# A change to a kernel

A Trainium2 kernel in raw Bass. Each change is traced through the code before it is run; then its result is given, and at the end why.

## The inputs

From the reference program:

~~~python
kernel_name = 'mk_sandwich_d1_jaxref_r4_17c95f'
~~~

The reference program's inputs, by name, type and shape:

~~~text
L0_attn_hidden_states: float32 [2, 2048, 256]
L0_attn_Wq: float32 [256, 256]
L0_attn_bq: float32 [256]
L0_attn_Wk: float32 [256, 256]
L0_attn_bk: float32 [256]
L0_attn_Wv: float32 [256, 256]
L0_attn_bv: float32 [256]
L0_attn_Wo: float32 [768, 256]
L0_attn_bo: float32 [256]
L0_attn_Wg: float32 [256, 3]
L0_attn_bg: float32 [3]
L0_attn_Wc: float32 [1024, 256]
L0_attn_bc: float32 [256]
L0_attn_Ws: float32 [256, 1]
L0_attn_bs: float32 [1]
L0_ffn_wqkv: float32 [2, 256, 1536]
L0_ffn_q_scale: float32 [2, 64]
L0_ffn_k_scale: float32 [2, 64]
L0_ffn_wo: float32 [2, 512, 256]
L0_ffn_ln_g: float32 [2, 256]
L0_ffn_ln_b: float32 [2, 256]
L0_ffn_w1: float32 [2, 256, 1364]
L0_ffn_b1: float32 [2, 1364]
L0_ffn_w2: float32 [2, 682, 256]
L0_ffn_b2: float32 [2, 256]
~~~

## The kernel

This version passes the check below. Parts that the changes do not touch are left out, as marked.

~~~python
from contextlib import ExitStack
import numpy as np
import concourse.bass as bass
from concourse import mybir
ALU = mybir.AluOpType
ACT = mybir.ActivationFunctionType
F32 = mybir.dt.float32
F32R = mybir.dt.float32r
AX_X = mybir.AxisListType.X
P = 128
B, N, D = 2, 2048, 256
DC = D // P
NB = B * N // P
BPB = N // P
# ... lines 15 to 17 left out
GT = GB * P
RATIO, SEL, WIN = 4, 128, 64
NCOMP = N // RATIO
SCALE = 0.25
WK = WIN + WIN // 2
ROUNDS = SEL // 8
DEPTH, HEADS, DH = 2, 8, 64
INNER = HEADS * DH
QK_SCALE = 8.0
# ... lines 27 to 33 stand in the diff
SHARE = 3 * INNER // (NG // 2)
SPLITS = 4 + NG // 2
def hs_slot(t):
    return t + t // BPB
def build(nc, x0, Wq, bq, Wk, bk, Wv, bv, Wo, bo, Wg, bg, Wc, bc, Ws, bs,
          wqkv, q_scale, k_scale, wo, ln_g, ln_b, w1, b1, w2, b2, rope_base, out):
    with ExitStack() as ctx:
        base = [(nc.sbuf_base + 63) // 64 * 64]
        def place(name, shape, dt=F32):
            size = 4 * int(np.prod(shape[1:]))
            at = base[0]
            base[0] += (size + 31) // 32 * 32
            assert base[0] <= nc.sbuf_top, (name, base[0])
            return nc.alloc_sbuf_tensor_at(name, shape, dt, offset=at)
        def sem(name):
            return ctx.enter_context(nc.semaphore(name))
        x_sb = place("x_sb", [P, NB, D])
        hs_attn = place("hs_attn", [P, NB + B, P])
        hs_ffn = place("hs_ffn", [P, NB + B, P])
        ident = place("ident", [P, P])
        mask_tab = place("mask_tab", [P, 2, P])
        mask_odd = place("mask_odd", [P, 2, P])
        mask_even = place("mask_even", [P, 2, P])
        neg_half = place("neg_half", [P, 16])
        warm = place("warm", [P, 1])
        raw = place("raw", [P, 3, 1536])
        qk_sc = place("qk_sc", [P, 2, DH])
        zero = place("zero", [P, 1])
        stage0_base = base[0]
        rope_at = base[0]
        rope = place("rope", [P, BPB, 2, 2, DH])
        wqkv_at = base[0]
        wqkv_hi = place("wqkv_hi", [P, DC, 3 * INNER], F32R)
        wqkv_lo = place("wqkv_lo", [P, DC, 3 * INNER], F32R)
        wo_sb = place("wo_sb", [P, INNER // P, D])
# ... lines 69 to 72 left out
        sc_x = place("sc_x", [P, 2, 2, DH])
        ln_gb = place("ln_gb", [P, 2, DC])
        b1_sb = place("b1_sb", [P, 2, FC])
        b2_sb = place("b2_sb", [P, D])
        work_base = base[0]
        h_in = place("h_in", [P, DC, P])
        hT_hi = place("hT_hi", [P, DC, P], F32R)
# ... lines 80 to 89 stand in the diff
        neg_max = place("neg_max", [P, HEADS])
        psums = place("psums", [P, HEADS])
        pinv = place("pinv", [P, HEADS])
        pT = place("pT", [P, 2, 4 * P])
        oT = place("oT", [P, INNER // P, P])
# ... lines 95 to 165 left out
        c_max = place("c_max", [P, 4])
        sel_m = place("sel_m", [P, 2, P])
        cT = place("cT", [P, DC, B * NCOMP + B * P])
        bank = ctx.enter_context(nc.psum_tensor("bank", [P, 8, 512], F32))
        x1_dram = nc.dram_tensor("x1_scratch", [NB, P, D], F32, kind="Internal").ap()
# ... lines 171 to 176 stand in the diff
            eng.drain().then_inc(phase_done, 1)
        def await_phase(eng, n):
            eng.wait_ge(phase_done, 5 * n)
            settle(eng)
        def end_phase(eng, n):
# ... lines 182 to 262 left out
        kv_zero = sem("kv_zero")
        h_staged = sem("h_staged")
        mask_set = sem("mask_set")
        hT_ps = sem("hT_ps")
        hT_hi_ready = sem("hT_hi_ready")
        hT_lo_ready = sem("hT_lo_ready")
        qk_raw = [sem("q_raw"), sem("k_raw")]
        v_raw = sem("v_raw")
        squares = [sem("squares_q"), sem("squares_k")]
        rotated = [sem("rotated_q"), sem("rotated_k")]
        ss_ready = [sem("ss_ready_q"), sem("ss_ready_k")]
        ss_floor = [sem("ss_floor_q"), sem("ss_floor_k")]
        r_ready = [sem("r_ready_q"), sem("r_ready_k")]
        z_ready = [sem("z_ready_q"), sem("z_ready_k")]
# ... lines 277 to 291 stand in the diff
        ot_ready = sem("ot_ready")
        wo_ps = sem("wo_ps")
        x_attn = sem("x_attn")
        hs_ffn_moved = sem("hs_ffn_moved")
# ... lines 296 to 452 left out
        def _(pool):
# ... lines 454 to 502 left out
            def double_norm_scale(b):
# ... lines 504 to 516 left out
                pool.tensor_scalar(m_t[:, 4:5], m_t[:, 3:4], 1e-5, 4.0, ALU.add, ALU.mult).then_inc(m_step, 1)
                pool.wait_ge(m_step, 7 * b + 6)
                pool.tensor_tensor(m_t[:, 5:6], m_t[:, 4:5], neg_half[:, 0:1], ALU.pow).then_inc(m_step, 1)
                pool.wait_ge(m_step, 7 * b + 7)
                pool.tensor_tensor(m_scale[:], m_t[:, 5:6], m_t[:, 0:1], ALU.mult).then_inc(m_scaled, 1)
# ... lines 522 to 525 left out
            with pool.Fori(0, NB - 2) as b:
# ... lines 527 to 532 left out
            for lay in range(DEPTH):
                pool.wait_ge(small_loaded, 64 * (lay + 1))
                settle(pool)
                pool.tensor_scalar(sc_x[:, 0, 0], qk_sc[:, 0], -QK_SCALE, None, ALU.mult).then_inc(sc_made, 1)
                pool.tensor_copy(sc_x[:, 0, 1], qk_sc[:, 1]).then_inc(sc_made, 1)
                for i, s in ((0, QK_SCALE), (1, -1.0)):
                    pool.tensor_scalar(sc_x[:, 1, i, 0:32], qk_sc[:, i, 32:64], s, None, ALU.mult).then_inc(sc_made, 1)
                    pool.tensor_scalar(sc_x[:, 1, i, 32:64], qk_sc[:, i, 0:32], -s, None, ALU.mult).then_inc(sc_made, 1)
                pool.wait_ge(sc_made, 18 + 6 * (lay + 1))
                sn = pT[:].rearrange("p a (t k d) -> p (a t) k d", k=2, d=32)
                for i, h in ((0, 0), (0, 1), (1, 0)):
# ... lines 544 to 581 stand in the diff
                        pool.wait_ge(nT_full, 2 * n + c + 1)
                        pool.wait_ge(nT_hi, 2 * n + c + 1)
                        settle(pool)
                        pool.tensor_tensor(h_lo[:, half, c], h_full[:, c], h_hi[:, half, c], ALU.subtract).then_inc(nT_lo, 1)
                n0 = lay * (NG + 1)
                pool.wait_ge(split_hi, SPLITS * lay + DC + 2)
                settle(pool)
                pool.tensor_tensor(w1_lo[:, 1], raw[:, 1, 0:2 * HID], w1_hi[:, 1], ALU.subtract)
# ... lines 590 to 594 left out
                def last_sum(g, i, load):
                    pool.wait_ge(f_norm, (g + 1) * GB)
                    pool.wait_ge(f_x1_loaded[i], 16 * load)
                    settle(pool)
                    pool.tensor_tensor(f_y[:, i], f_y[:, i], f_x1[:, i], ALU.add).then_inc(f_sum, 1)
                def group(u, i, before):
# ... lines 601 to 604 left out
                    pool.tensor_tensor(x_sb[:, bass.ds(g * GB, GB), :], x_sb[:, bass.ds(g * GB, GB), :],
                                       b2_sb[:, None, :].broadcast_to([P, GB, D]), ALU.add).then_inc(b2_added, 1)
# ... lines 607 to 633 left out
        def _(act):
# ... lines 635 to 692 left out
            def win_exp(j):
                act.wait_ge(win_m, j + 1)
                act.activation(pw[:], pw[:], ACT.Exp, bias=w_max[:, 0:1], scale=-1.0,
# ... lines 696 to 701 left out
            with act.Fori(0, NB) as j:
                act.wait_ge(win_pt_ps, j + 1)
                act.activation(pTw[0:WK, :], bank[0:WK, 4, 0:P], ACT.Copy).then_inc(win_pt, 1)
                act.wait_ge(win_c_ps, j + 1)
                act.activation(cTw[:], bank[:, 5, 0:2 * P].rearrange("p (m q) -> p m q", m=DC), ACT.Copy).then_inc(win_c, 1)
                win_exp(j + 1)
                win_front(j + 2)
                win_qk(j + 2)
            end_phase(act, 3)
            act.wait_ge(raw_attn, 16)
            for c in range(DC):
# ... lines 713 to 779 stand in the diff
                for c in range(DC):
                    act.activation(w1_hi[:, c], raw[:, c, 0:2 * HID], ACT.Copy).then_inc(split_hi, 1)
                raw_w2 = raw[:, 2, :].rearrange("p (c n) -> p c n", n=D)
                act.activation(w2_hi[0:FW, 0:FC - 1], raw_w2[0:FW, 0:FC - 1], ACT.Copy).then_inc(split_hi, 1)
                act.activation(w2_hi[0:fw(FC - 1), FC - 1], raw_w2[0:fw(FC - 1), FC - 1], ACT.Copy).then_inc(split_hi, 1)
                await_phase(act, 5 + 4 * lay)
                def norm_hi(n, half):
                    for c in range(DC):
                        act.wait_ge(nT_ps, 1 + n + 1)
                        act.activation(h_hi[:, half, c], bank[:, 6 + c], ACT.Identity, bias=ln_gb[:, 1, c:c + 1],
                                       scale=ln_gb[:, 0, c:c + 1]).then_inc(nT_hi, 1)
# ... lines 791 to 794 left out
                with act.Fori(0, NG // 2) as u:
# ... lines 796 to 813 left out
        def _(pe):
# ... lines 815 to 927 left out
            def win_scores(j):
                pe.wait_ge(win_q, 4 * j + 4)
                pe.wait_ge(win_k, 2 * j + 2)
                for m in range(DC):
                    mm = pe.matmul(bank[:, 3, 0:WK], qTw[:, m].rearrange("p a b -> p (a b)"), kTw[:, m], start=(m == 0), stop=(m == DC - 1))
                mm.then_inc(win_s, 1)
# ... lines 934 to 938 left out
            with pe.Fori(0, NB) as j:
                pe.wait_ge(win_p, j + 1)
                pe.transpose(bank[0:WK, 4, 0:P], pw[:], ident[:]).then_inc(win_pt_ps, 1)
                win_values(j + 1, 0)
                pe.wait_ge(win_pt, j + 1)
                for m in range(DC):
                    mm = pe.matmul(bank[:, 5, m * P:(m + 1) * P], vw[0:WK, m * P:(m + 1) * P], pTw[0:WK, :], start=True, stop=True)
                mm.then_inc(win_c_ps, 1)
# ... lines 947 to 950 left out
                pe.wait_ge(win_add, 1 + j)
                for m in range(DC):
                    mm = pe.matmul(bank[:, 6, 0:D], cTw[:, m], wo3_sb[:, 2 * DC + m], start=(m == 0), stop=(m == DC - 1))
                mm.then_inc(win_o, 1)
# ... lines 955 to 1059 stand in the diff
                    for c in range(DC):
                        for i in range(GB):
                            tr = pe.transpose(bank[:, 6 + c, i * P:(i + 1) * P], hn[:, i, c * P:(c + 1) * P], ident[:])
                    tr.then_inc(nT_ps, 1)
                def up(k, j, half):
# ... lines 1065 to 1067 left out
                    for to, first, done in ((0, HID, g_ps), (2, 0, a_ps)):
                        if to == 2 and j >= 2:
                            pe.wait_ge(act_ready, FC * k + j - 1)
                        cols = slice(first + j * FW, first + j * FW + w)
                        for c in range(DC):
                            pe.matmul(bank[0:w, to + j % 2], w1_hi[:, c, cols], h_hi[:, half, c], start=(c == 0), stop=False)
                            pe.matmul(bank[0:w, to + j % 2], w1_lo[:, c, cols], h_hi[:, half, c], start=False, stop=False)
                            mm = pe.matmul(bank[0:w, to + j % 2], w1_hi[:, c, cols], h_lo[:, half, c], start=False, stop=(c == DC - 1))
                        mm.then_inc(done, 1)
# ... lines 1077 to 1106 left out
        def _(dve):
# ... lines 1108 to 1293 left out
            for c in range(DC):
                dve.wait_ge(split_hi, c + 1)
                dve.tensor_tensor(wqkv_lo[:, c], raw[:, c], wqkv_hi[:, c], ALU.subtract)
            for lay in range(DEPTH):
                dve.wait_ge(sc_made, 18 + 6 * (lay + 1))
                cs = raw[:, 2, 0:BPB * 64].rearrange("p (t k d) -> p t k d", t=BPB, k=2)
                for i in range(2):
                    for h in range(2):
                        dve.tensor_tensor(rope[:, :, 0, i, 32 * h:32 * h + 32], cs[:, :, i, :],
                                          sc_x[:, 0, i, 32 * h:32 * h + 32][:, None, :].broadcast_to([P, BPB, 32]), ALU.mult)
                sn = pT[:].rearrange("p a (t k d) -> p (a t) k d", k=2, d=32)
# ... lines 1305 to 1408 stand in the diff
                        t = g * GB + b
                        dve.bn_stats(bst[:, b, 0], x_sb[:, t, 0:P]).then_inc(n_stats, 1)
                        dve.bn_stats(bst[:, b, 1], hs_ffn[:, t + t // BPB, :]).then_inc(n_stats, 1)
                    dve.wait_ge(n_stats, 2 * GB * (n + 1))
                    settle(dve)
                    for b in range(GB):
                        dve.bn_aggr(mv[:, b], bst[:, b].rearrange("p a s -> p (a s)")).then_inc(n_aggr, 1)
                def norm_apply(n, g):
                    dve.wait_ge(n_rs, n + 1)
                    dve.wait_ge(nT_ps, 1 + n)
                    settle(dve)
                    for b in range(GB):
                        t = g * GB + b
                        for c, src in enumerate((x_sb[:, t, 0:P], hs_ffn[:, t + t // BPB, :])):
                            dve.tensor_scalar(hn[:, b, c * P:(c + 1) * P], src, mv[:, b, 0:1], rstd[:, b:b + 1],
                                              ALU.subtract, ALU.mult).then_inc(n_norm, 1)
                def norm_full(n):
                    dve.wait_ge(nT_lo, 1 + 2 * n)
                    for c in range(DC):
                        dve.wait_ge(nT_hi, 2 * n + c + 1)
                        dve.tensor_scalar(h_full[:, c], bank[:, 6 + c], ln_gb[:, 0, c:c + 1], ln_gb[:, 1, c:c + 1], ALU.mult, ALU.add).then_inc(nT_full, 1)
# ... lines 1430 to 1513 left out
    half = np.arange(0, DH, 2, dtype=np.float32)
# ... lines 1515 to 1518 left out
    scale = base[None, :] ** (((t - N // 2) / 64.0).astype(np.float64))[:, None]
# ... lines 1520 to 1537 left out
~~~

## The check

Each version is built for the chip and then run in the instruction-level simulator with its race detector on. The run must end, and the outputs must be finite and agree with the reference within bounds. A version can fail by a data race, a semaphore race, a deadlock, NaN or inf, wrong values, a read of memory that it has not written, or a refusal by the build. The simulator fills memory that was never written with NaN and refuses most reads of bytes that still belong to an earlier tile.

## Change 1, to the kernel above

~~~diff
--- before.py
+++ after.py
@@ -27,7 +27,7 @@
 HID = 682
 FC = 6
 FW = 114
-BIG = 1e30
+BIG = 1e25
 MARK = -3.4e38
 def fw(j):
     return min(FW, HID - j * FW)
@@ -80,10 +80,10 @@
         hT_lo = place("hT_lo", [P, DC, P], F32R)
         qk_cos = place("qk_cos", [P, 2, INNER])
         qk_sin = place("qk_sin", [P, 2, INNER])
-        qk_sq = qk_sin
+        qk_sq = place("qk_sq", [P, 2, INNER])
         sumsq = place("sumsq", [P, 2 * HEADS])
-        rnorm = place("rnorm", [P, 2 * HEADS])
-        qT = place("qT", [P, HEADS // 2, 2, P])
+        rnorm = place("rnorm", [P, 3 * HEADS])
+        qT = place("qT", [P, HEADS // 2, P])
         kT = place("kT", [P, HEADS // 2, 2, P])
         v_sb = place("v_sb", [P, 2, INNER])
         prob = place("prob", [P, HEADS, 2, P])
@@ -171,6 +171,18 @@
         consts_ready = sem("consts_ready")
         phase_done = sem("phase_done")
         waited = sem("waited")
+        HIDDEN = (2, 3, 1, 0, 5, 4, 7, 6)
+        EXPED = (2, 3, 0, 1, 4, 7, 5, 6)
+        INVERTED = (1, 0, 2, 3)
+        P_DVE = (2, 0, 4, 6)
+        P_ACT = (3, 1, 5, 7)
+        TURNED = (1, 0, 3, 2)
+        def nth(order, k, x):
+            return len(order) * k + order.index(x) + 1
+        def live(n, lag):
+            return type(n) is not int or 0 <= n - lag < NB
+        def follows(b, n):
+            return type(b) is not int or b >= n
         def settle(eng):
             eng.sem_inc(waited, 1)
         def arrive(eng):
@@ -277,15 +289,14 @@
         qk_ready = [sem("q_ready"), sem("k_ready")]
         qkT_ps = [sem("qT_ps"), sem("kT_ps")]
         kT_ready = sem("kT_ready")
-        q_even = sem("q_even")
-        q_odd = sem("q_odd")
+        qT_ready = sem("qT_ready")
         v_ready = sem("v_ready")
-        s_ready = sem("s_ready")
+        s_ready = [sem("s_ready_a"), sem("s_ready_b")]
         masked = sem("masked")
         exped = sem("exped")
         inverted = sem("inverted")
-        p_even = sem("p_even")
-        p_odd = sem("p_odd")
+        p_dve = sem("p_dve")
+        p_act = sem("p_act")
         pt_ps = sem("pt_ps")
         pt_ready = sem("pt_ready")
         pv_done = sem("pv_done")
@@ -544,38 +555,45 @@
                     pool.tensor_tensor(rope[:, :, 1, i, 32 * h:32 * h + 32], sn[:, :, i, :],
                                        sc_x[:, 1, i, 32 * h:32 * h + 32][:, None, :].broadcast_to([P, BPB, 32]), ALU.mult)
                 end_phase(pool, 4 + 4 * lay)
-                def stage_h(t):
-                    pool.tensor_copy(h_in[:, 0], x_sb[:, t, 0:P]).then_inc(h_staged, 1)
-                    pool.tensor_copy(h_in[:, 1], hs_attn[:, t + t // BPB, :]).then_inc(h_staged, 1)
-                def front(f):
-                    for which in range(2):
-                        part = slice(which * HEADS, (which + 1) * HEADS)
-                        pool.wait_ge(ss_floor[which], f + 1)
+                k0 = lay * NB
+                def stage_h(b):
+                    if follows(b, 1):
+                        pool.wait_ge(hT_ps, k0 + b)
                         settle(pool)
-                        pool.tensor_tensor(rnorm[:, part], sumsq[:, part], neg_half[:, part], ALU.pow).then_inc(r_ready[which], 1)
-                        if which == 0:
-                            pool.wait_ge(rotated[0], 2 * f + 2)
-                            pool.tensor_tensor(qk_cos[:, 0], qk_cos[:, 0], qk_sin[:, 0], ALU.add).then_inc(z_ready[0], 1)
-                f0 = lay * (NB + 1)
-                stage_h(0)
+                    pool.tensor_copy(h_in[:, 0], x_sb[:, b, 0:P]).then_inc(h_staged, 1)
+                    pool.tensor_copy(h_in[:, 1], hs_attn[:, b + b // BPB, :]).then_inc(h_staged, 1)
+                def root(b, which, part):
+                    pool.wait_ge(ss_floor[which], k0 + b + 1)
+                    settle(pool)
+                    pool.tensor_tensor(rnorm[:, part * HEADS:(part + 1) * HEADS], sumsq[:, which * HEADS:(which + 1) * HEADS],
+                                       neg_half[:, 0:HEADS], ALU.pow).then_inc(r_ready[which], 1)
+                def add_up(b, which):
+                    pool.wait_ge(rotated[which], 2 * (k0 + b) + 2)
+                    settle(pool)
+                    pool.tensor_tensor(qk_cos[:, which], qk_cos[:, which], qk_sin[:, which], ALU.add).then_inc(z_ready[which], 1)
+                def next_mask(b):
+                    pool.wait_ge(masked, nth(HIDDEN, k0 + b, 6))
+                    settle(pool)
+                    pool.tensor_copy(mask_even[:, 1], mask_tab[:, ((b // 2 + 1) % (BPB // 2) + (BPB // 2 - 1)) // (BPB // 2)]).then_inc(mask_set, 1)
+                def step(n, i):
+                    if live(n, 2):
+                        root(n - 2, 1, 2)
+                        add_up(n - 2, 1)
+                        add_up(n - 2, 0)
+                    if live(n, 0):
+                        stage_h(n)
+                    if i == 1 and live(n, 3) and live(n, 1):
+                        next_mask(n - 3)
+                    if live(n, 2):
+                        root(n - 2, 0, i)
                 pool.tensor_copy(mask_even[:, 1], mask_tab[:, 0]).then_inc(mask_set, 1)
-                front(f0)
-                for t in (1, 2):
-                    pool.wait_ge(hT_ps, f0 + lay + t)
-                    settle(pool)
-                    stage_h(t)
-                with pool.Fori(0, NB // 2) as u:
+                for n in range(4):
+                    step(n, n % 2)
+                with pool.Fori(2, NB // 2) as u:
                     for i in range(2):
-                        t = u * 2 + i
-                        front(f0 + t + 1)
-                        if i == 0:
-                            pool.wait_ge(masked, (lay * NB + t + 1) * HEADS + 2 * lay)
-                            settle(pool)
-                            pool.tensor_copy(mask_even[:, 1], mask_tab[:, ((u + 1) % (BPB // 2) + (BPB // 2 - 1)) // (BPB // 2)]).then_inc(mask_set, 1)
-                        pool.wait_ge(hT_ps, f0 + lay + t + 3)
-                        pool.wait_ge(x_attn, 1 + lay * NB + t)
-                        settle(pool)
-                        stage_h((t + 3) % NB)
+                        step(u * 2 + i, i)
+                for n in range(NB, NB + 4):
+                    step(n, n % 2)
                 end_phase(pool, 5 + 4 * lay)
                 def norm_lo(n, half):
                     for c in range(DC):
@@ -713,67 +731,90 @@
                 act.activation(wqkv_hi[:, c], raw[:, c], ACT.Copy).then_inc(split_hi, 1)
             for lay in range(DEPTH):
                 act.wait_ge(x_made, NB)
-                act.activation(qT[:], zero[:, 0:1, None, None].broadcast_to([P, HEADS // 2, 2, P]), ACT.Copy).then_inc(kv_zero, 1)
                 act.activation(kT[:, :, 1], zero[:, 0:1, None].broadcast_to([P, HEADS // 2, P]), ACT.Copy).then_inc(kv_zero, 1)
                 act.activation(v_sb[:, 1], zero[:].broadcast_to([P, INNER]), ACT.Copy).then_inc(kv_zero, 1)
                 end_phase(act, 4 + 4 * lay)
-                def hi(g):
-                    act.wait_ge(hT_ps, g + 1)
-                    act.activation(hT_hi[:], bank[:, 5, 0:2 * P].rearrange("p (c t) -> p c t", c=DC), ACT.Copy).then_inc(hT_hi_ready, 1)
-                def square(f, which):
-                    act.wait_ge(qk_raw[which], f + 1)
+                k0 = lay * NB
+                def hi(b):
+                    act.wait_ge(hT_ps, k0 + b + 1)
+                    act.activation(hT_hi[:], bank[:, 3, 0:2 * P].rearrange("p (c t) -> p c t", c=DC), ACT.Copy).then_inc(hT_hi_ready, 1)
+                def square(b, which):
+                    act.wait_ge(qk_raw[which], k0 + b + 1)
+                    if follows(b, 1):
+                        act.wait_ge(ss_ready[which], k0 + b)
                     act.activation(qk_sq[:, which], bank[:, which], ACT.Square).then_inc(squares[which], 1)
-                def q_out(f):
-                    act.wait_ge(qkT_ps[0], f + 1)
-                    act.activation(qT[DH:P, :, 1, :], bank[DH:P, 0].rearrange("p (c t) -> p c t", t=P), ACT.Copy).then_inc(q_odd, 1)
-                def v_out(f, half):
-                    act.wait_ge(v_raw, f + 1)
+                def q_out(b):
+                    act.wait_ge(qkT_ps[0], k0 + b + 1)
+                    act.activation(qT[:], bank[:, 0].rearrange("p (c t) -> p c t", t=P), ACT.Copy).then_inc(qT_ready, 1)
+                def k_out(b, half):
+                    act.wait_ge(qkT_ps[1], k0 + b + 1)
+                    act.activation(kT[:, :, half], bank[:, 1].rearrange("p (c t) -> p c t", t=P), ACT.Copy).then_inc(kT_ready, 1)
+                def v_out(b, half):
+                    act.wait_ge(v_raw, k0 + b + 1)
+                    if follows(b, 1):
+                        act.wait_ge(pv_done, nth(TURNED, k0 + b - 1, 2))
                     act.activation(v_sb[:, half], bank[:, 2], ACT.Copy).then_inc(v_ready, 1)
-                def exponent(k, h):
-                    act.wait_ge(masked, HEADS * k + 2 * lay + h + 1)
+                def exponent(b, h):
+                    act.wait_ge(masked, nth(HIDDEN, k0 + b, h))
                     act.activation(prob[:, h], prob[:, h], ACT.Exp, bias=neg_max[:, h:h + 1], scale=-1.0,
                                    accum_out=psums[:, h:h + 1]).then_inc(exped, 1)
-                def weigh_odd(k, h):
-                    act.wait_ge(inverted, HEADS * k + h + 1)
-                    act.activation(prob[:, h], prob[:, h], ACT.Copy, scale=pinv[:, h:h + 1]).then_inc(p_odd, 1)
-                def probs_out(k, j):
-                    act.wait_ge(pt_ps, 4 * k + j + 1)
+                def weigh(b, h):
+                    act.wait_ge(inverted, nth(INVERTED, k0 + b, h // 2))
+                    act.activation(prob[:, h], prob[:, h], ACT.Copy, scale=pinv[:, h:h + 1]).then_inc(p_act, 1)
+                def probs_out(b, j):
+                    act.wait_ge(pt_ps, nth(TURNED, k0 + b, j))
                     if j >= 2:
-                        act.wait_ge(pv_done, 4 * k + j - 1)
-                    act.activation(pT[:, j % 2], bank[:, 5 + j % 2], ACT.Copy).then_inc(pt_ready, 1)
-                f0 = lay * (NB + 1)
-                hi(f0 + lay)
-                square(f0, 0)
-                square(f0, 1)
-                v_out(f0, 0)
-                hi(f0 + lay + 1)
-                act.wait_ge(kv_zero, 3 * lay + 3)
-                q_out(f0)
-                with act.Fori(0, NB // 2) as u:
+                        act.wait_ge(pv_done, nth(TURNED, k0 + b, j - 2))
+                    elif follows(b, 1):
+                        act.wait_ge(pv_done, nth(TURNED, k0 + b - 1, j + 2))
+                    act.activation(pT[:, j % 2], bank[:, 6 - j % 2], ACT.Copy).then_inc(pt_ready, 1)
+                def values_out(b):
+                    act.wait_ge(pv_done, nth(TURNED, k0 + b, 2))
+                    if follows(b, 1):
+                        act.wait_ge(wo_ps, k0 + b)
+                    act.activation(oT[:], bank[:, 7].rearrange("p (c t) -> p c t", t=P), ACT.Copy).then_inc(ot_ready, 1)
+                def step(n, i):
+                    if live(n, 2):
+                        exponent(n - 2, 3)
+                    if live(n, 3):
+                        probs_out(n - 3, 3)
+                        probs_out(n - 3, 2)
+                    if live(n, 2):
+                        exponent(n - 2, 0)
+                        exponent(n - 2, 1)
+                        weigh(n - 2, 3)
+                        v_out(n - 2, i)
+                        exponent(n - 2, 4)
+                        exponent(n - 2, 7)
+                        exponent(n - 2, 5)
+                        exponent(n - 2, 6)
+                    if live(n, 0):
+                        hi(n)
+                    if live(n, 2):
+                        weigh(n - 2, 1)
+                    if live(n, 1):
+                        k_out(n - 1, 1 - i)
+                        q_out(n - 1)
+                    if live(n, 0):
+                        square(n, 1)
+                    if live(n, 2):
+                        weigh(n - 2, 5)
+                        probs_out(n - 2, 1)
+                        weigh(n - 2, 7)
+                        probs_out(n - 2, 0)
+                    if live(n, 3):
+                        values_out(n - 3)
+                    if live(n, 0):
+                        square(n, 0)
+                    if live(n, 1):
+                        exponent(n - 1, 2)
+                for n in range(4):
+                    step(n, n % 2)
+                with act.Fori(2, NB // 2) as u:
                     for i in range(2):
-                        k = lay * NB + u * 2 + i
-                        f = f0 + u * 2 + i + 1
-                        for h in range(4):
-                            exponent(k, h)
-                        square(f, 0)
-                        weigh_odd(k, 1)
-                        exponent(k, 4)
-                        exponent(k, 5)
-                        square(f, 1)
-                        weigh_odd(k, 3)
-                        probs_out(k, 0)
-                        probs_out(k, 1)
-                        exponent(k, 6)
-                        exponent(k, 7)
-                        weigh_odd(k, 5)
-                        weigh_odd(k, 7)
-                        probs_out(k, 2)
-                        probs_out(k, 3)
-                        hi(f + lay + 1)
-                        act.wait_ge(pv_done, 4 * k + 4)
-                        act.activation(oT[:], bank[:, 7].rearrange("p (c t) -> p c t", t=P), ACT.Copy).then_inc(ot_ready, 1)
-                        q_out(f)
-                        v_out(f, 1 - i)
+                        step(u * 2 + i, i)
+                for n in range(NB, NB + 4):
+                    step(n, n % 2)
                 arrive(act)
                 act.activation(warm[:], warm[:], ACT.Gelu).then_inc(gate_exp, 1)
                 act.wait_ge(raw_ffn, 48 * (lay + 1))
@@ -955,105 +996,118 @@
             end_phase(pe, 3)
             for lay in range(DEPTH):
                 end_phase(pe, 4 + 4 * lay)
-                def transposes(g):
-                    pe.wait_ge(h_staged, 2 * (g + lay) + 2)
+                k0 = lay * NB
+                def transposes(b):
+                    pe.wait_ge(h_staged, 2 * (k0 + b) + 2)
+                    if follows(b, 2):
+                        pe.wait_ge(masked, nth(HIDDEN, k0 + b - 2, 6))
                     for c in range(DC):
-                        tr = pe.transpose(bank[:, 5, c * P:(c + 1) * P], h_in[:, c], ident[:])
+                        tr = pe.transpose(bank[:, 3, c * P:(c + 1) * P], h_in[:, c], ident[:])
                     tr.then_inc(hT_ps, 1)
-                def project(f, s):
-                    to, c = divmod(s, 2)
-                    if s == 0:
-                        pe.wait_ge(hT_hi_ready, f + lay + 1)
-                        pe.wait_ge(hT_lo_ready, f + lay + 1)
-                    if s == 4:
-                        pe.wait_ge(v_ready, 1 + f)
+                def project(b, to, free, done):
+                    if to == 1:
+                        pe.wait_ge(hT_hi_ready, k0 + b + 1)
+                        pe.wait_ge(hT_lo_ready, k0 + b + 1)
+                    if follows(b, 1):
+                        pe.wait_ge(free, k0 + b + (1 if to == 2 else 0))
                     cols = slice(to * INNER, (to + 1) * INNER)
-                    pe.matmul(bank[:, to], hT_hi[:, c], wqkv_hi[:, c, cols], start=(c == 0), stop=False)
-                    pe.matmul(bank[:, to], hT_hi[:, c], wqkv_lo[:, c, cols], start=False, stop=False)
-                    mm = pe.matmul(bank[:, to], hT_lo[:, c], wqkv_hi[:, c, cols], start=False, stop=(c == 1))
-                    if s in (1, 3):
-                        mm.then_inc(qk_raw[to], 1)
-                    if s == 5:
-                        mm.then_inc(v_raw, 1)
-                def turn_qk(f, which):
-                    pe.wait_ge(qk_ready[which], f + 1)
+                    for c in range(DC):
+                        pe.matmul(bank[:, to], hT_hi[:, c], wqkv_hi[:, c, cols], start=(c == 0), stop=False)
+                        pe.matmul(bank[:, to], hT_hi[:, c], wqkv_lo[:, c, cols], start=False, stop=False)
+                        mm = pe.matmul(bank[:, to], hT_lo[:, c], wqkv_hi[:, c, cols], start=False, stop=(c == DC - 1))
+                    mm.then_inc(done, 1)
+                def turn_qk(b, which):
+                    pe.wait_ge((z_ready[0], qk_ready[1])[which], k0 + b + 1)
                     for c in range(HEADS // 2):
                         tr = pe.transpose(bank[:, which, c * P:(c + 1) * P], qk_cos[:, which, c * P:(c + 1) * P], ident[:])
                     tr.then_inc(qkT_ps[which], 1)
-                def scores(k, j):
+                def scores(b, part):
+                    if part == 0:
+                        pe.wait_ge(kT_ready, k0 + b + 1)
+                        pe.wait_ge(qT_ready, k0 + b + 1)
+                        if follows(b, 1):
+                            pe.wait_ge(masked, nth(HIDDEN, k0 + b - 1, 6))
+                    else:
+                        pe.wait_ge(masked, nth(HIDDEN, k0 + b, 0))
+                    for j in (2 * part, 2 * part + 1):
+                        for e in range(2):
+                            rows64 = slice(e * DH, (e + 1) * DH)
+                            mm = pe.matmul(bank[:, 3 + e, (j % 2) * 2 * P:(j % 2 + 1) * 2 * P], qT[rows64, j],
+                                           kT[rows64, j].rearrange("p a b -> p (a b)"), start=True, stop=True)
+                    mm.then_inc(s_ready[part], 1)
+                def project_out(b, more):
+                    pe.wait_ge(ot_ready, k0 + b + 1)
+                    pe.wait_ge(pt_ready, nth(TURNED, k0 + b + (1 if more else 0), 3))
+                    if not more:
+                        pe.wait_ge(x_attn, 1 + k0 + b)
+                    for c in range(INNER // P):
+                        mm = pe.matmul(bank[:, 5, 0:D], oT[:, c], wo_sb[:, c], start=(c == 0), stop=(c == INNER // P - 1))
+                    mm.then_inc(wo_ps, 1)
+                def turn_probs(b, j):
+                    if j == 1 and follows(b, 2):
+                        pe.wait_ge(x_attn, k0 + b)
+                    if j == 0 and follows(b, 1):
+                        pe.wait_ge(pt_ready, nth(TURNED, k0 + b - 1, 2))
                     if j >= 2:
-                        pe.wait_ge(masked, HEADS * k + 2 * lay + 2 * j - 2)
-                    for e in range(2):
-                        mm = pe.matmul(bank[:, 3 + j % 2, e * 2 * P:(e + 1) * 2 * P], qT[:, j, e],
-                                       kT[:, j].rearrange("p a b -> p (a b)"), start=True, stop=True)
-                    mm.then_inc(s_ready, 1)
-                def project_out(k, c):
-                    mm = pe.matmul(bank[:, 6, 0:D], oT[:, c], wo_sb[:, c], start=(c == 0), stop=(c == INNER // P - 1))
-                    if c == INNER // P - 1:
-                        mm.then_inc(wo_ps, 1)
-                def turn_probs(k, j):
+                        pe.wait_ge(pt_ready, nth(TURNED, k0 + b, j - 2))
+                    for h in (2 * j, 2 * j + 1):
+                        if h % 2 == 0:
+                            pe.wait_ge(p_dve, nth(P_DVE, k0 + b, h))
+                        else:
+                            pe.wait_ge(p_act, nth(P_ACT, k0 + b, h))
+                        for c in range(2):
+                            tr = pe.transpose(bank[:, 6 - j % 2, ((h % 2) * 2 + c) * P:((h % 2) * 2 + c + 1) * P], prob[:, h, c], ident[:])
+                    tr.then_inc(pt_ps, 1)
+                def values(b, j):
                     if j == 1:
-                        pe.wait_ge(x_attn, 1 + k)
-                    if j >= 2:
-                        pe.wait_ge(pt_ready, 4 * k + j - 1)
-                    for h in (2 * j, 2 * j + 1):
-                        pe.wait_ge((p_even, p_odd)[h % 2], HEADS // 2 * k + j + 1)
-                        for c in range(2):
-                            tr = pe.transpose(bank[:, 5 + j % 2, ((h % 2) * 2 + c) * P:((h % 2) * 2 + c + 1) * P], prob[:, h, c], ident[:])
-                    tr.then_inc(pt_ps, 1)
-                def values(k, j):
-                    pe.wait_ge(pt_ready, 4 * k + j + 1)
+                        pe.wait_ge(v_ready, 1 + k0 + b + 1)
+                        if follows(b, 1):
+                            pe.wait_ge(ot_ready, k0 + b)
+                    pe.wait_ge(pt_ready, nth(TURNED, k0 + b, j))
                     for c in range(2):
                         for e in range(2):
                             h = 2 * j + e
                             mm = pe.matmul(bank[e * DH:(e + 1) * DH, 7, j * P:(j + 1) * P], v_sb[:, c, h * DH:(h + 1) * DH],
                                            pT[:, j % 2, (e * 2 + c) * P:(e * 2 + c + 1) * P], start=(c == 0), stop=(c == 1))
                     mm.then_inc(pv_done, 1)
-                f0 = lay * (NB + 1)
-                transposes(f0 + lay)
-                for s in range(6):
-                    project(f0, s)
-                transposes(f0 + lay + 1)
-                turn_qk(f0, 0)
-                turn_qk(f0, 1)
-                pe.wait_ge(kT_ready, f0 + 1)
-                pe.wait_ge(q_even, f0 + 1)
-                pe.wait_ge(q_odd, f0 + 1)
+                def step(n):
+                    if live(n, 3):
+                        values(n - 3, 2)
+                    if live(n, 4):
+                        project_out(n - 4, live(n, 3))
+                    if live(n, 1):
+                        project(n - 1, 2, v_ready, v_raw)
+                    if live(n, 0):
+                        transposes(n)
+                    if live(n, 1):
+                        turn_qk(n - 1, 1)
+                        turn_qk(n - 1, 0)
+                    if live(n, 2):
+                        turn_probs(n - 2, 1)
+                        turn_probs(n - 2, 0)
+                    if live(n, 0):
+                        project(n, 1, kT_ready, qk_raw[1])
+                    if live(n, 1):
+                        scores(n - 1, 0)
+                    if live(n, 0):
+                        project(n, 0, qT_ready, qk_raw[0])
+                    if live(n, 2):
+                        turn_probs(n - 2, 3)
+                        turn_probs(n - 2, 2)
+                        values(n - 2, 1)
+                        values(n - 2, 0)
+                    if live(n, 1):
+                        scores(n - 1, 1)
+                    if live(n, 2):
+                        values(n - 2, 3)
                 pe.wait_ge(wo_loaded, 16 * 8 * (lay + 1))
-                scores(lay * NB, 0)
-                with pe.Fori(0, NB // 2) as u:
+                for n in range(4):
+                    step(n)
+                with pe.Fori(2, NB // 2) as u:
                     for i in range(2):
-                        k = lay * NB + u * 2 + i
-                        f = f0 + u * 2 + i + 1
-                        scores(k, 1)
-                        project(f, 0)
-                        project(f, 1)
-                        scores(k, 2)
-                        project(f, 2)
-                        project(f, 3)
-                        scores(k, 3)
-                        turn_probs(k, 0)
-                        turn_probs(k, 1)
-                        values(k, 0)
-                        project(f, 4)
-                        values(k, 1)
-                        turn_probs(k, 2)
-                        turn_probs(k, 3)
-                        project(f, 5)
-                        values(k, 2)
-                        transposes(f + lay + 1)
-                        values(k, 3)
-                        turn_qk(f, 0)
-                        turn_qk(f, 1)
-                        pe.wait_ge(ot_ready, k + 1)
-                        project_out(k, 0)
-                        project_out(k, 1)
-                        project_out(k, 2)
-                        pe.wait_ge(kT_ready, f + 1)
-                        pe.wait_ge(q_even, f + 1)
-                        pe.wait_ge(q_odd, f + 1)
-                        scores(k + 1, 0)
-                        project_out(k, 3)
+                        step(u * 2 + i)
+                for n in range(NB, NB + 5):
+                    step(n)
                 end_phase(pe, 5 + 4 * lay)
                 def turn_norm(n):
                     pe.wait_ge(n_norm, 8 * (n + 1))
@@ -1305,104 +1359,104 @@
                 dve.tensor_tensor(rope[:, :, 1, 1, 32:64], sn[:, :, 1, :],
                                   sc_x[:, 1, 1, 32:64][:, None, :].broadcast_to([P, BPB, 32]), ALU.mult)
                 end_phase(dve, 4 + 4 * lay)
-                def lo(g):
-                    dve.wait_ge(hT_hi_ready, g + 1)
-                    dve.tensor_tensor(hT_lo[:], bank[:, 5, 0:2 * P].rearrange("p (c t) -> p c t", c=DC), hT_hi[:], ALU.subtract).then_inc(hT_lo_ready, 1)
-                def cosines(f, t, which):
-                    dve.wait_ge(squares[which], f + 1)
+                k0 = lay * NB
+                def lo(b):
+                    dve.wait_ge(hT_hi_ready, k0 + b + 1)
+                    dve.tensor_tensor(hT_lo[:], bank[:, 3, 0:2 * P].rearrange("p (c t) -> p c t", c=DC), hT_hi[:], ALU.subtract).then_inc(hT_lo_ready, 1)
+                def cosines(b, which):
+                    dve.wait_ge(squares[which], k0 + b + 1)
                     dve.tensor_tensor(qk_cos[:, which].rearrange("p (h d) -> p h d", d=DH), bank[:, which].rearrange("p (h d) -> p h d", d=DH),
-                                      rope[:, t % BPB, 0, which][:, None, :].broadcast_to([P, HEADS, DH]), ALU.mult).then_inc(rotated[which], 1)
-                def sines(t, which):
+                                      rope[:, b % BPB, 0, which][:, None, :].broadcast_to([P, HEADS, DH]), ALU.mult).then_inc(rotated[which], 1)
+                def sines(b, which):
+                    dve.wait_ge(squares[which], k0 + b + 1)
                     dve.tensor_tensor(qk_sin[:, which].rearrange("p (h a d) -> p h a d", a=2, d=DH // 2),
                                       bank[:, which].rearrange("p (h a d) -> p h a d", a=2, d=DH // 2)[:, :, ::-1, :],
-                                      rope[:, t % BPB, 1, which].rearrange("p (a d) -> p a d", a=2)[:, None, :, :].broadcast_to([P, HEADS, 2, DH // 2]),
+                                      rope[:, b % BPB, 1, which].rearrange("p (a d) -> p a d", a=2)[:, None, :, :].broadcast_to([P, HEADS, 2, DH // 2]),
                                       ALU.mult).then_inc(rotated[which], 1)
-                def sums(f, which):
-                    dve.wait_ge(squares[which], f + 1)
-                    dve.tensor_reduce(sumsq[:, which * HEADS:(which + 1) * HEADS], qk_sq[:, which].rearrange("p (h d) -> p h d", d=DH),
+                def sums(b, which):
+                    part = slice(which * HEADS, (which + 1) * HEADS)
+                    dve.wait_ge(squares[which], k0 + b + 1)
+                    dve.tensor_reduce(sumsq[:, part], qk_sq[:, which].rearrange("p (h d) -> p h d", d=DH),
                                       AX_X, ALU.add).then_inc(ss_ready[which], 1)
-                def floor_sums(f, which):
-                    part = slice(which * HEADS, (which + 1) * HEADS)
-                    dve.wait_ge(ss_ready[which], f + 1)
+                    dve.wait_ge(ss_ready[which], k0 + b + 1)
                     settle(dve)
                     dve.tensor_scalar(sumsq[:, part], sumsq[:, part], 1e-24, None, ALU.max).then_inc(ss_floor[which], 1)
-                def add_k(f):
-                    dve.wait_ge(rotated[1], 2 * f + 2)
-                    dve.tensor_tensor(qk_cos[:, 1], qk_cos[:, 1], qk_sin[:, 1], ALU.add).then_inc(z_ready[1], 1)
-                def normalise(f, which):
-                    dve.wait_ge(r_ready[which], f + 1)
-                    dve.wait_ge(z_ready[which], f + 1)
-                    z = qk_cos[:, which].rearrange("p (h d) -> p h d", d=DH)
-                    dve.tensor_tensor(z, z, rnorm[:, which * HEADS:(which + 1) * HEADS, None].broadcast_to([P, HEADS, DH]), ALU.mult).then_inc(qk_ready[which], 1)
-                def k_out(f, half):
-                    dve.wait_ge(qkT_ps[1], f + 1)
-                    dve.tensor_copy(kT[:, :, half], bank[:, 1].rearrange("p (c t) -> p c t", t=P)).then_inc(kT_ready, 1)
-                def q_even_out(f):
-                    dve.wait_ge(qkT_ps[0], f + 1)
-                    dve.tensor_copy(qT[0:DH, :, 0], bank[0:DH, 0].rearrange("p (c t) -> p c t", t=P)).then_inc(q_even, 1)
-                f0 = lay * (NB + 1)
-                def hide(i, k, h):
-                    mask = (mask_even, mask_odd)[i]
-                    dve.wait_ge(s_ready, 4 * k + lay + h // 2 + 1)
+                def normalise_k(b):
+                    dve.wait_ge(r_ready[1], k0 + b + 1)
+                    dve.wait_ge(z_ready[1], k0 + b + 1)
+                    z = qk_cos[:, 1].rearrange("p (h d) -> p h d", d=DH)
+                    dve.tensor_tensor(z, z, rnorm[:, 2 * HEADS:3 * HEADS, None].broadcast_to([P, HEADS, DH]), ALU.mult).then_inc(qk_ready[1], 1)
+                def hide(b, h, odd):
+                    mask = (mask_even, mask_odd)[odd]
+                    if h == 2:
+                        dve.wait_ge(r_ready[0], k0 + b + 1)
+                        if not odd:
+                            dve.wait_ge(mask_set, lay * (NB // 2) + b // 2 + 1)
+                    if h in (2, 5):
+                        dve.wait_ge(s_ready[h // 4], k0 + b + 1)
+                        settle(dve)
+                    dve.tensor_tensor_reduce(prob[:, h].rearrange("p a b -> p (a b)"),
+                                             bank[:, 3 + h % 2, (h // 2 % 2) * 2 * P:(h // 2 % 2 + 1) * 2 * P],
+                                             mask[:].rearrange("p a b -> p (a b)"), rnorm[:, odd * HEADS + h:odd * HEADS + h + 1], 3e38, ALU.add, ALU.min,
+                                             neg_max[:, h:h + 1]).then_inc(masked, 1)
+                def inverses(b, p, last):
+                    dve.wait_ge(exped, nth(EXPED, k0 + b, last))
+                    dve.reciprocal(pinv[:, 2 * p:2 * p + 2], psums[:, 2 * p:2 * p + 2]).then_inc(inverted, 1)
+                    dve.wait_ge(inverted, nth(INVERTED, k0 + b, p))
                     settle(dve)
-                    dve.tensor_tensor_reduce(prob[:, h].rearrange("p a b -> p (a b)"), bank[:, 3 + (h // 2) % 2, (h % 2) * 2 * P:(h % 2 + 1) * 2 * P],
-                                             mask[:].rearrange("p a b -> p (a b)"), 1.0, 3e38, ALU.add, ALU.min, neg_max[:, h:h + 1]).then_inc(masked, 1)
-                lo(f0 + lay)
-                for which in range(2):
-                    sums(f0, which)
-                    floor_sums(f0, which)
-                    cosines(f0, 0, which)
-                    sines(0, which)
-                lo(f0 + lay + 1)
-                add_k(f0)
-                normalise(f0, 0)
-                normalise(f0, 1)
-                q_even_out(f0)
-                k_out(f0, 0)
-                dve.wait_ge(mask_set, lay * (NB // 2 + 1) + 1)
-                hide(0, lay * NB, 0)
-                hide(0, lay * NB, 1)
-                with dve.Fori(0, NB // 2) as u:
-                    for i in range(2):
-                        t = u * 2 + i
-                        k = lay * NB + t
-                        f = f0 + t + 1
-                        def weigh(h):
-                            for e in range(2):
-                                dve.wait_ge(exped, HEADS * k + h + e + 1)
-                                dve.reciprocal(pinv[:, h + e:h + e + 1], psums[:, h + e:h + e + 1]).then_inc(inverted, 1)
-                            dve.wait_ge(inverted, HEADS * k + h + 1)
-                            dve.tensor_scalar(prob[:, h], prob[:, h], pinv[:, h:h + 1], None, ALU.mult).then_inc(p_even, 1)
-                        hide(i, k, 2)
-                        hide(i, k, 3)
+                def weigh(h):
+                    dve.tensor_scalar(prob[:, h], prob[:, h], pinv[:, h:h + 1], None, ALU.mult).then_inc(p_dve, 1)
+                def add_rows(b):
+                    dve.wait_ge(wo_ps, k0 + b + 1)
+                    dve.tensor_tensor(x_sb[:, b, :], bank[:, 5, 0:D], x_sb[:, b, :], ALU.add).then_inc(x_attn, 1)
+                def step(n, i):
+                    if live(n, 2):
+                        hide(n - 2, 7, i)
+                    if live(n, 1):
+                        cosines(n - 1, 0)
+                    if live(n, 2):
+                        hide(n - 2, 6, i)
+                    if live(n, 1):
+                        normalise_k(n - 1)
+                    if live(n, 2):
+                        inverses(n - 2, 0, 1)
+                        weigh(2)
                         weigh(0)
-                        weigh(2)
-                        hide(i, k, 4)
-                        hide(i, k, 5)
-                        sums(f, 0)
-                        cosines(f, t + 1, 0)
-                        floor_sums(f, 0)
-                        hide(i, k, 6)
-                        hide(i, k, 7)
-                        sines(t + 1, 0)
-                        sums(f, 1)
+                    if live(n, 4):
+                        add_rows(n - 4)
+                    if live(n, 0):
+                        lo(n)
+                    if live(n, 1):
+                        sums(n - 1, 0)
+                    if live(n, 2):
+                        inverses(n - 2, 2, 5)
+                        inverses(n - 2, 3, 6)
                         weigh(4)
                         weigh(6)
-                        floor_sums(f, 1)
-                        cosines(f, t + 1, 1)
-                        sines(t + 1, 1)
-                        add_k(f)
-                        normalise(f, 0)
-                        normalise(f, 1)
-                        q_even_out(f)
-                        k_out(f, 1 - i)
-                        lo(f + lay + 1)
-                        if i == 1:
-                            dve.wait_ge(mask_set, lay * (NB // 2 + 1) + u + 2)
-                        hide(1 - i, k + 1, 0)
-                        hide(1 - i, k + 1, 1)
-                        dve.wait_ge(wo_ps, k + 1)
-                        dve.tensor_tensor(x_sb[:, t, :], bank[:, 6, 0:D], x_sb[:, t, :], ALU.add).then_inc(x_attn, 1)
+                    if live(n, 0):
+                        sums(n, 1)
+                    if live(n, 1):
+                        hide(n - 1, 2, 1 - i)
+                        hide(n - 1, 3, 1 - i)
+                        hide(n - 1, 1, 1 - i)
+                    if live(n, 0):
+                        sines(n, 1)
+                    if live(n, 1):
+                        hide(n - 1, 0, 1 - i)
+                    if live(n, 0):
+                        sines(n, 0)
+                        cosines(n, 1)
+                    if live(n, 1):
+                        inverses(n - 1, 1, 3)
+                        hide(n - 1, 5, 1 - i)
+                        hide(n - 1, 4, 1 - i)
+                for n in range(4):
+                    step(n, n % 2)
+                with dve.Fori(2, NB // 2) as u:
+                    for i in range(2):
+                        step(u * 2 + i, i)
+                for n in range(NB, NB + 5):
+                    step(n, n % 2)
                 end_phase(dve, 5 + 4 * lay)
                 def norm_stats(n, g):
                     for b in range(GB):
~~~

### Trace

1. Hunks in order.
 - `BIG` goes from 1e30 to 1e25.
 - `qk_sq` gets its own [P,2,INNER] buffer (4096 B). `rnorm` grows to 24 columns (+32 B). `qT` loses its zero half (4096 to 2048 B).
 - The order tuples and `nth`, `live`, `follows` are added.
 - Semaphores: `qT_ready`, `s_ready[2]`, `p_dve`, `p_act` replace the older ones.
 - Pool, act, pe and dve attention loops become software-pipelined `step(n)`: a prologue of 4, `Fori(2, NB // 2)`, and an epilogue of 4 or 5.
 - PSUM: bank 3 now holds hT and even-head scores, bank 4 odd heads, banks 5 and 6 turned probabilities, bank 5 also wo, bank 7 values.

2. Space. Growth is 4096 + 32 − 2048 = 2080 B per partition. The work-area total cannot be formed because lines are left out. Closed as small.

3. `nth`. NB = 2·2048/128 = 32. `nth(HIDDEN, k0+b, 6)` = 8(k0+b)+8. DVE issue order for block b: step b+1 hides 2,3,1,0,5,4; step b+2 begins with 7,6. That equals HIDDEN. In step n the hides of n−2 (7,6) precede those of n−1, so counts are contiguous.
 - EXPED (2,3,0,1,4,7,5,6): act does `exponent(n-1,2)` last in step n, then 3,0,1,4,7,5,6 in the next. Matches.
 - INVERTED (1,0,2,3): pair 1 in step b+1, then 0,2,3. Matches, each increment being one per pair.
 - P_DVE (2,0,4,6): weigh 2,0,4,6. `inverses(n-1,1,3)` issues no weigh itself; weigh(2) follows `inverses(n-2,0,1)`, whose wait on inverted covers pair 1 as well. Matches.
 - P_ACT (3,1,5,7): matches.
 - TURNED (1,0,3,2): turn_probs 1,0,3,2; probs_out 1,0 then next step 3,2; values 1,0,3, then 2 in the next step. All match.

4. Does scores use the unscaled q? `turn_qk(b,0)` waits `z_ready[0]`, so q goes in without its norm; hide multiplies by rnorm through the scalar of `tensor_tensor_reduce`, where 1.0 stood. Signs: masks stay additive, and exp uses scale −1 with min as before. sc_x[0,0] carries −QK_SCALE. With mask after scaling the value is scale·score + mask, provided the scalar applies to in0 alone (in0·scalar op0 in1). If the scale applied to the sum, a mask of BIG·rnorm still masks; this would explain 1e30 to 1e25: rnorm can be as large as 1e12 (1e-24 to the −1/2), 1e25·1e12 = 1e37 < 3e38. The mask values are 0 or BIG by the look of the lines, so either reading gives right values. The change of BIG is consistent with it.

5. rnorm parts. `root(n-2,0,i)` writes part i; hide reads `odd*HEADS+h`. Pool step n with i = n%2 handles block n−2, same parity; hide(n-2,·,i) and hide(n-1,·,1−i) use block parity. Match. `root(...,1,2)` writes columns 16–23, read by normalise_k. sumsq columns of `which` are used. `neg_half` has 16 columns.
 - WAR on rnorm part i: the next writer is block b+2, whose root waits ss_floor[0] > b+2. DVE's sums(b+2,0) in step b+3 comes after hide(b,6) in step b+2; DVE completes in order with semaphore increments. Is it a formal order? The ss_floor wait follows later DVE instructions on a FIFO, with a settle. Closed.

6. Pipeline offsets: pool at step n does root(n−2), add_up(n−2). PE turn_qk(n−1) at step n. So pool's step is shifted by one: pool step n serves PE step n−1. Pool step n: stage_h(n) waits hT_ps ≥ n, transposes(n−1) at PE step n−1. Does PE step n−1 depend on pool later than step n's start? In PE step n−1, transposes(n−1) precede turn_qk(n−2), which needs z_ready from pool step n's start add_up(n−2), before stage_h(n). No cycle. root(n−2,0) comes after stage_h(n), which needs hT_ps(n−1), satisfied by PE step n−1 early.
 - hide(n−2,2) in DVE step n−1 needs root(n−2,0): needs hT_ps n, i.e. transposes(n−1) in PE step n−1, waiting masked(n−3, 6) in DVE step n−1's start. Fine.

7. Mask update. `next_mask(n-3)` at i=1: block b = n−3 even, waits masked through head 6 of b, then writes mask_even for b+2. In pool step b+3, before root(b+1,0). DVE: hide(b,6) is in step b+2; hide(b+2,2) is in step b+3 and waits mask_set ≥ lay·16 + (b+2)/2 + 1. Counts: one initially, then b=0,2,..: `live(n,3) and live(n,1)`: n odd 3..31 plus n=32 even excluded; n=33 has live(33,1) false (32 not < 32). So n=3..31 odd: 15; total 16 = NB/2. Needed for b=30: 16+… = 15+1 = 16. Matches, lay 1 from 16. Value: (b/2+1) % 8, + 7, // 8: 0 when block index in batch is 0, else 1. Correct. Inside Fori, `live` with a non-int returns true, n from 4 to 31, lags fine.

8. PSUM bank 3. PE step n: transposes(n) write bank 3 cols 0–255 after masked(n−2,6) = all hides of n−2. Read by hi (act) and lo (DVE). scores(n−1,0) write bank 3 after project(n,1), which waits hT_hi_ready and hT_lo_ready for n. DVE lo precedes. In the epilogue step 32: no project(n,1), scores(31,0) waits masked(30,6); no transposes. Step 1: transposes(1) with `follows(1,2)` false; bank 3 last held hT of block 0, read by hi(0), lo(0), awaited by project(0,1). Fine. scores part 1 writes banks 3, 4 after masked(HIDDEN,0), count 4: heads 2,3,1,0. Good. Between scores(n−1,1) and next step's transposes the wait covers. Act hi and DVE lo ordered by hT_hi_ready.
 - Part 0 concurrency: j=0,1 for e=0,1 uses rows 0–63 and 64–127 as different row tiles, into banks 3 and 4 respectively. Different banks for different row tiles, so no row-tile collision. Head h=2j+e in bank 3+h%2 column (j%2)·256; hide agrees.

9. Can hide read bank 3 while PE writes it? hide waits h=2: s_ready[0], h=5: s_ready[1]. hide order 5,4,7,6 all after s_ready[1]. Closed.

10. Banks 0 and 1. project(n,1) writes bank 1, free=kT_ready ≥ k0+n: k_out(n−1) done. Readers for block n: act square(n,1), DVE sines(n,1), cosines(n,1); turn_qk(n,1) rewrites bank 1 after qk_ready[1]; normalise waits z_ready → rotated. Act square precedes DVE by squares. Good. Bank 0: turn_qk(b,0) waits z_ready[0], requires rotated[0] 2(k0+b)+2: sines(n,0) then cosines(n−1,0) next step. Good.
 - bank 0/1 collision DVE vs act: DVE sines(n,1) after squares; q_out(n−1) of act reads bank 0 before project(n,0). DVE reads after square. Closed.

11. qk_cos WAR. cosines(n,1) writes qk_cos[1] at DVE step n; its earlier reader is PE turn_qk(n−1,1), before k_out(n−1) → kT_ready → project(n,1) → squares(n). Closed. sines(n,0) writes qk_sin[0]: read by add_up(n−1,0) → z_ready[0] → turn_qk → qT_ready → project(n,0). Closed. qk_sq: square waits ss_ready[which] ≥ k0+b, the reduce done. sumsq: sums(n,1) overwrites columns read by root(n−1,1); root → r_ready → normalise_k(n−1) wait earlier in the same DVE step (normalise at step n handles n−1, before sums(n,1)). For which=0: sums(n−1,0) overwrites what root(n−2,0) reads; hide(n−2,2) in step n−1 waited r_ready[0] ≥ n−1. Closed.

12. kT: k_out(n−1, 1−i) overwrites the half holding block n−3, needed by scores(n−2). scores(n−2) at PE step n−1, parts 0 and 1, precede turn_qk(n−1,1) in PE step n; qkT_ps wait orders. qT likewise. v: v_out(n−2,i) writes half i, held v of n−4, used by values(n−3); waits pv_done nth(b−1,2) = all of n−3. values(n−3,2) at PE step n start precedes project(n−1,2). Within PE step n: project(n−1,2) waits v_ready ≥ 1+k0+n−1, i.e. v_out(n−2), preceded by act exponent(n−2,1), weigh(n−2,3). The leading 1 of v_ready precedes the layers, by the old code's `1 + f`. Previously v_ready counted NB+1 per layer, now NB; k0 agrees.

13. Deadlock at act step n: v_out(n−2) needs v_raw(n−2) from PE step n−1 start and pv_done nth(n−3,2) PE step n start. probs_out(n−3,3): pt_ps from PE step n−1. values_out(n−3) waits pv_done and wo_ps ≥ k0+n−3: project_out(n−4) in PE step n, which waits pt_ready(n−3, 2's predecessor 3). act weigh(n−2,1) waits inverted pair 0, DVE step n. hi(n) precedes it and needs transposes(n), after project(n−1,2), after v_out(n−2), earlier in act. Good. DVE step n: normalise_k(n−1) needs pool step n+1: root(n−1,1): ss_floor[1] from DVE step n−1. add_up(n−1,1) rotated from step n−1; good. But pool step n must finish: root(n−2,0), ss_floor[0] from sums(n−2,0) DVE step n−1. next_mask(n−3): masked from DVE n−1. Good. add_up(n−1,0) needs cosines(n−1,0) at step n start. Good. add_rows(n−4): wo_ps PE step n start, needs ot_ready(n−4) act step n−1 and pt_ready nth(n−3,3). inverses(n−2,2,5) waits exped 5: the exponents before hi(n) need hide; lo(n) waits hi(n) after act's exponents 6. Good. k_out/q_out in act then square(n,1) needs project(n,1), after turn_probs(n−2,1),(n−2,0): p_dve 0, p_act 3,1. weigh(1) at act precedes. Good. hide(n−1,2) at DVE needs scores(n−1,0) after project(n,1); free. project(n,0) needs qT_ready(n−1). turn_probs(n−2,3) needs p_act 7 and pt_ready of 1; act order: weigh5, probs_out1, weigh7, probs_out0. Good. square(n,0) is after values_out(n−3): fine. inverses(n−1,1,3) at DVE step n waits exped count 2 = exponent(n−1,3), at act step n+1 start. Then hide(n−1,5),(4). act exponent(n−1,3) needs masked 2 only; act must end step n: exponent(n−1,2). Good. scores(n−1,1) waits masked head 0 after values; fine.

14. Bank 5: project_out(n−4) writes after pt_ready nth(n−3,3) (probs_out of bank 5 done); turn_probs(n−2,1) waits x_attn ≥ k0+b = k0+n−2, with 1 initial: add_rows through n−4 gives k0+n−3+1 = k0+n−2. Correct. Epilogue step 35: `more` false for n−3=32, waits x_attn 1+k0+31: earlier rows. Good. Bank 6 for j=0 waits pt_ready (b−1,2). turn_probs(·,1) bank 5 against probs_out(b−1,3): project_out wait covers, except b=1 (n=3): project_out(−1) dead; `follows(1,2)` false. PE step 3 turn_probs(1,1) writes bank 5 while act probs_out(0,3) may read it. Earlier in PE step 3: values(0,2) waits pt_ready nth(0,2)=4, and probs_out 3 is count 3. Closed. Bank 7: values(b,1) waits ot_ready k0+b for b≥1. pT slots: probs_out waits pv_done. prob: hide(n−1,2) at DVE step n overwrites prob[2] of block n−2, read by PE turn_probs(n−2,1) at PE step n; scores(n−1,0) comes after turn_probs(·,1),(·,0), so s_ready[0] orders heads 0–3. Heads 4–7: s_ready[1] after turn_probs 3,2. neg_max, psums: exponent(b,h) preceded; pinv: inverses(n−1,1) overwrites pinv[2:4] read by act weigh(n−2,3), ordered through p_act → turn_probs → s_ready. psums[2] overwritten by exponent(n−1,2) after inverses(n−2): masked(n−1,2) follows on DVE. Closed.

15. Layer boundary. `follows(0,1)` false at lay 1; phases separate. The counters now rise by NB per layer for hT_ps and by 2·NB for h_staged. Any unseen user of `qT`, `s_ready`, or earlier counts of h_staged is not shown. `stage_h` of x_sb at lay 1 reads after a phase. h_in write before hT_ps closed.

16. Operands: the `tensor_tensor_reduce` scale as an AP is new; an SBUF [P,1] pointer scalar beside SBUF mask and PSUM input, one PSUM tensor, is the form the Trainium skill's Vector page allows. The DVE read of rnorm is awaited at h=2 only, and later heads follow.

17. Weighing: counts match, orders close, no cycle appears. The riskiest new access is `turn_probs(1,1)` into bank 5 without its x_attn wait, closed by `values(0,2)` waiting on pt_ready count 4. Remaining doubt rests on the pointer scalar in the reduce and on unprinted lines. The forecast is a pass.

Verdict before the run: it passes the check (chance of passing: 75 in 100).

### Result

The version passed the check.

## Why change 1 passed

A near version failed with a data race:

~~~text
PsumBankConflict: PSUM bank conflict (core 0): PE WRITE(bank) and the earlier DVE READ(bank) both use PSUM bank 5, partitions 0-31, and nothing orders them: the earlier instruction is DVE instruction #1789 and engine PE is only synchronized with DVE instructions through #1788.
Prior Instruction I-6972 : DVE TensorTensor wait:S[wo_ps]>=31 out=[dt.float32@x_sb_49_set+7680:[[8192, 128], [1, 256]]] in=[dt.float32@bank_set+2560:[[4096, 128], [1, 256]], dt.float32@x_sb_49_set+7680:[[8192, 128], [1, 256]]] op=AluOpType.add  update:S[x_attn]++1
[cut]
~~~

From that version to this one:

~~~diff
--- before.py
+++ after.py
@@ -1039,4 +1039,6 @@
                     pe.wait_ge(ot_ready, k0 + b + 1)
                     pe.wait_ge(pt_ready, nth(TURNED, k0 + b + (1 if more else 0), 3))
+                    if not more:
+                        pe.wait_ge(x_attn, 1 + k0 + b)
                     for c in range(INNER // P):
                         mm = pe.matmul(bank[:, 5, 0:D], oT[:, c], wo_sb[:, c], start=(c == 0), stop=(c == INNER // P - 1))
~~~

In the drain, bank 5 could most easily have broken. `add_rows(b)` reads `bank[:, 5, 0:D]` on DVE, and the next `project_out` overwrites it from PE.

`project_out(0)` has no earlier row add in its layer. For `project_out(1)` through `project_out(30)`, an earlier PE wait covers this. `turn_probs(n-3, 1)`, one step back, waits `x_attn` for `k0 + n - 3`. With the one increment that precedes the layers, that means rows through block n−5. At n=34, `turn_probs(31, 1)` in step 33 has waited for 31, so rows 0 to 29 are added before `project_out(30)`.

In step 34 `live(34, 2)` is false and no `turn_probs` runs. At n=35 `project_out(31)` would therefore follow `add_rows(30)` with no order. `more` is `live(35, 3)`, false, so `pe.wait_ge(x_attn, 1 + k0 + b)` waits for 32 in layer 0, which is 1 plus rows 0 to 30.

The near version lacks that line. Its message names the bank 5 read waiting `S[wo_ps]>=31` at `x_sb_49_set+7680`; 7680 is 30·256, so it is `add_rows(30)`. PE was synchronized one DVE instruction short. The PE write is likely `project_out(31)`, whose instruction the cut message does not print. The rule, that a bank's reader must be ordered before the next writer on another engine, is in the PSUM page and the message.

On a chip. No chip run of this version is shown, and a pass in the simulator leaves that open.

The trace in hindsight. The forecast was right. Step 14 decided it: it took `turn_probs(n−2,1)` as the steady guard of bank 5, with `x_attn` reaching k0+n−2, and then found the drain's own wait, "`more` false for n−3=32, waits x_attn 1+k0+31". Both counts recompute. Step 17 named `turn_probs(1,1)` as the riskiest access; that one closes as it says, but the near version broke at the last `project_out`. Step 4 left open where the pointer scalar enters `tensor_tensor_reduce`; since that step finds either reading right, `hide` alone does not tell which holds. Step 15 left unprinted users of renamed buffers, which the pass settles for the simulator only.

To carry over. When a software-pipelined loop gets a drain, check for each reused PSUM bank whether the wait that guards it belongs to a stage that `live` switches off earlier than the stage it protects.
